# A change to a kernel

A Trainium2 kernel in raw Bass. Each change is traced through the code before it is run; then its result is given, and at the end why.

## The inputs

From the reference program:

~~~python
kernel_name = 'mk_decoder_postln_d2_seqx_r8_d99d10'
~~~

The reference program's inputs, by name, type and shape:

~~~text
x: float32 [64, 128, 128]
ctx_1024: float32 [64, 77, 128]
fside_BxSxS2_0: float32 [64, 128, 77]
mask_BxSxS2_ik1: int32 [64, 128, 77]
L0_attn_fw_Win: float32 [128, 512]
L0_attn_fw_convw: float32 [256, 4]
L0_attn_fw_convb: float32 [256]
L0_attn_fw_Wx: float32 [256, 40]
L0_attn_fw_Wdt: float32 [8, 256]
L0_attn_fw_bdt: float32 [256]
L0_attn_fw_Alog: float32 [256, 16]
L0_attn_fw_D: float32 [256]
L0_attn_fw_Wout: float32 [256, 128]
L0_attn_bw_Win: float32 [128, 512]
L0_attn_bw_convw: float32 [256, 4]
L0_attn_bw_convb: float32 [256]
L0_attn_bw_Wx: float32 [256, 40]
L0_attn_bw_Wdt: float32 [8, 256]
L0_attn_bw_bdt: float32 [256]
L0_attn_bw_Alog: float32 [256, 16]
L0_attn_bw_D: float32 [256]
L0_attn_bw_Wout: float32 [256, 128]
L0_attn_fwn_w: float32 [128]
L0_attn_fwn_b: float32 [128]
L0_attn_fin_w: float32 [128]
L0_attn_fin_b: float32 [128]
L0_attn_ff_W1: float32 [128, 256]
L0_attn_ff_b1: float32 [256]
L0_attn_ff_W2: float32 [256, 128]
L0_attn_ff_b2: float32 [128]
L0_xattn_wq_k: float32 [128, 128]
L0_xattn_wq_b: float32 [128]
L0_xattn_wk_k: float32 [128, 128]
L0_xattn_wk_b: float32 [128]
L0_xattn_wv_k: float32 [128, 128]
L0_xattn_wv_b: float32 [128]
L0_xattn_wo_k: float32 [128, 128]
L0_xattn_wo_b: float32 [128]
L0_ffn_ln1_g: float32 [128]
L0_ffn_ln1_b: float32 [128]
L0_ffn_ln2_g: float32 [128]
L0_ffn_ln2_b: float32 [128]
L0_ffn_wq: float32 [128, 128]
L0_ffn_bq: float32 [128]
L0_ffn_wk: float32 [128, 128]
L0_ffn_bk: float32 [128]
L0_ffn_wv: float32 [128, 128]
L0_ffn_bv: float32 [128]
L0_ffn_wo: float32 [128, 128]
L0_ffn_bo: float32 [128]
L0_ffn_gate_w: float32 [128, 8]
L0_ffn_gate_b: float32 [8]
L0_ffn_w1: float32 [8, 128, 512]
L0_ffn_b1: float32 [8, 512]
L0_ffn_w2: float32 [8, 512, 128]
L0_ffn_b2: float32 [8, 128]
L1_attn_Wq: float32 [128, 128]
L1_attn_Wk: float32 [128, 128]
L1_attn_Wv: float32 [128, 128]
L1_attn_Wo: float32 [128, 128]
L1_attn_qn_w: float32 [8]
L1_attn_kn_w: float32 [8]
L1_xattn_wq_w: float32 [128, 128]
L1_xattn_wq_b: float32 [128]
L1_xattn_wk_w: float32 [128, 128]
L1_xattn_wk_b: float32 [128]
L1_xattn_wv_w: float32 [128, 128]
L1_xattn_wv_b: float32 [128]
L1_xattn_wo_w: float32 [128, 128]
L1_xattn_wo_b: float32 [128]
L1_ffn_clip_x: float32 [1]
L1_ffn_clip_down: float32 [1]
L1_ffn_w_gate: float32 [352, 128]
L1_ffn_w_up: float32 [352, 128]
L1_ffn_w_down: float32 [128, 352]
~~~

## The kernel

This version passes the check below. Parts that the changes do not touch are left out, as marked.

~~~python
from contextlib import ExitStack
import numpy as np
import concourse.bass as bass
from concourse import mybir
F32 = mybir.dt.float32
BF16 = mybir.dt.bfloat16
I32 = mybir.dt.int32
ALU = mybir.AluOpType
ACT = mybir.ActivationFunctionType
AX = mybir.AxisListType
P = 128
B, S, D = 64, 128, 128
S2 = 77
H, DH = 16, 8
GB = 4
NG = B // GB
GT = GB * S
# ... lines 18 to 21 left out
        self.sem, self.per = sem, per
    def at(self, t, j=0):
        v = t * self.per + j
        return max(v, 0) if isinstance(v, int) else v
class Chain:
    def __init__(self, sem):
        self.sem, self.base, self.n = sem, 0, 0
    def start(self, base):
        self.base, self.n = base, 0
    def next(self):
        self.n += 1
        return self.base + self.n
def looped(eng, sem, turns, per, prologue, body, tail):
    chain = Chain(sem)
    prologue(eng, chain)
    base = chain.n
    chain.start(base)
    body(eng, chain, 0)
    base += chain.n
    with eng.Fori(1, turns - 1) as i:
        chain.start((i - 1) * per + base)
        body(eng, chain, i)
    assert chain.n == per, chain.n
    base += (turns - 2) * per
    chain.start(base)
    body(eng, chain, turns - 1)
    chain.start(base + chain.n)
    tail(eng, chain)
def attention(nc, const, banks, tag, x_in, x_out, wq, wk, wv, wo, scale, bq=None, bk=None, bv=None, bo=None,
              ctx=None, mask=None, gate=None, ln=None, rms=None, normed=True):
    sk = S if ctx is None else S2
    kt = GB * sk
    PARTS = 3
# ... lines 55 to 66 stand in the diff
        slot = {"x": -8, "qt": -7, "kt": -6, "qn": -3, "kn": -2, "v": 3}
        later = {"v": 1, "high": 0, "middle": 1, "squares": 0, "root": 1, "norm": 2}
    elif ln is not None:
        slot, later = {"x": -5, "q": -4, "k": -3, "v": 3}, {"v": 3, "high": 1, "middle": 2}
    else:
        slot, later = {"x": -7, "q": -5, "c": -4, "k": -3, "v": 3}, {"v": 3, "high": 1, "middle": 2}
    out_at = 3 if ctx is None else 2
    uses = sorted(slot, key=lambda u: slot[u])
    NU = len(uses)
    nu = {u: n for n, u in enumerate(uses)}
    Q, K = ("qn", "kn") if rms else ("q", "k")
    part_slot = (slot[Q], slot[K])
    LOADS = 1 + (ctx is not None) + (mask is not None)
    def due(z, now, i, l, last):
        g = 2 * i + l + (1 if z >= 0 else 2)
        return now == z % 16 and not (last and g >= NG), g, (1 - l if z >= 0 else l)
    with ExitStack() as st:
        def sb(name, shape, dt=F32):
            return st.enter_context(nc.sbuf_tensor(f"{tag}_{name}", shape, dt))
        def sem(name, per=1):
            return Count(nc.alloc_semaphore(f"{tag}_{name}"), per)
        dram_q = nc.dram_tensor(f"{tag}_q_parts", (2, PARTS, P, GT), BF16, kind="Internal").ap()
# ... lines 89 to 96 left out
        cx = sb("cx", [P, GB, D]) if ctx is not None else None
# ... lines 98 to 100 left out
        gp = sb("gp", [P, 2, GB, S2]) if gate is not None else None
        xn = sb("xn", [P, GB, D]) if ln is not None else None
        xT = sb("xT", [P, GT])
        cT = sb("cT", [P, kt]) if ctx is not None else xT
        qf = sb("qf", [P, 2, GT])
        qr = sb("qr", [P, 2, GT])
        qp = sb("qp", [P, 2, PARTS, GT], BF16)
        qtok = sb("qtok", [P, 2, GB, D]) if rms else None
        sq = sb("sq", [P, 2, GB * D]) if rms else None
        ms = sb("ms", [P, 3, 2, GB * H]) if rms else None
        eps = sb("eps", [P, 1]) if rms else None
        Qs = sb("Qs", [P, 2, H, GT], BF16)
        Ks = sb("Ks", [P, 2, H, kt], BF16)
        vS = sb("vS", [P, 2, GB, D])
        vB = sb("vB", [P, 2, H, VT])
        sm = sb("sm", [P, 2, H, S2]) if mask is not None else None
        den = sb("den", [P, 8, H]) if gate is not None else None
        nm = sb("nm", [P, 2, 3, H])
        nmp = sb("nmp", [P, 2, PARTS, H], BF16)
        nmT = sb("nmT", [P, 2, S], BF16)
        pT = sb("pT", [P, 2, H, S])
        ou = sb("ou", [P, 2, S])
        rden = sb("rden", [P, H])
        on = sb("on", [P, D])
        oT = sb("oT", [P, S])
        r = sb("r", [P, 2, D])
        stat = sb("stat", [P, 2, 8])
        var = sb("var", [P, 2, 2])
        lst = sb("lst", [P, GB, 8]) if ln is not None else None
        lvar = sb("lvar", [P, 2, GB]) if ln is not None else None
        s_w = sem("weights"); s_setup = sem("setup"); s_zero = sem("zeroed"); s_xp = sem("x_loaded"); s_xr = [sem(f"residual_loaded{l}", 16) for l in range(2)]
        s_xpfree = sem("x_used"); s_pb = sem("proj_written", NU); s_pf = sem("proj_evacuated", NU)
        s_hi = sem("hi_ready", 2); s_r1 = sem("rest1_ready", 2)
        s_mid = sem("mid_ready", 2); s_lo = sem("lo_ready", 2)
        s_ps = sem("parts_stored", 16 * (PARTS + 1)); s_stk = [sem(f"stack_loaded{l}", 16 * FILLS) for l in range(2)]
# ... lines 136 to 142 stand in the diff
        s_ot = sem("out_turned"); s_on = sem("out_normed"); s_o2 = sem("out_turned_back"); s_oT = sem("oT")
        s_y = sem("y"); s_r = sem("residual"); s_v = sem("var"); s_pw = sem("pow"); s_xo = sem("x_done") if normed else s_r
        s_xb = sem("residual_biased"); s_store = sem("stored"); s_bq = sem("q_bias_scaled"); s_dve = nc.alloc_semaphore(f"{tag}_dve_done")
        s_pool = nc.alloc_semaphore(f"{tag}_pool_chain")
        s_step = nc.alloc_semaphore(f"{tag}_passed")
        s_use = s_st if gate is None else s_S
# ... lines 149 to 155 stand in the diff
        o_g = x_out.rearrange("(g b) t d -> g t b d", b=GB)
# ... lines 157 to 162 stand in the diff
        def _(sp):
            n = 0
            def load_w(dst, src):
                sp.dma_start(dst, src).then_inc(s_w.sem, 16)
            for j, t in enumerate((wq, wk, wv, wo)):
                load_w(w[:, j, :], t)
            for j, t in enumerate((bq, bk)):
                if t is not None:
                    load_w(bqk[:, j:j + 1], t.rearrange("(d a) -> d a", a=1))
            if rms:
                for j, t in enumerate(rms):
                    load_w(bqk[:, j:j + 1], t)
            if bv is not None:
                load_w(bvb[:], bv.rearrange("(a d) -> a d", a=1).to_broadcast([P, D]))
# ... lines 177 to 181 left out
            def load_x(g, par):
# ... lines 183 to 185 left out
                if ctx is not None:
                    sp.dma_start(cx[0:S2], ctx.rearrange("(g b) t d -> g t b d", b=GB)[g]).then_inc(s_xp.sem, 16)
                if mask is not None:
                    sp.dma_start(mi[:], mask.rearrange("(g b) t d -> g t b d", b=GB)[g]).then_inc(s_xp.sem, 16)
            def load_gate(g, par):
                if gate is not None:
                    sp.wait_ge(s_pg.sem, s_pg.at((g - 1) * GB))
                    sp.sem_inc(s_step, 1)
                    sp.dma_start(gp[:, par], gate.rearrange("(g b) t d -> g t b d", b=GB)[g]).then_inc(s_gp[par].sem, 16)
            def save_parts(g, par):
                def save(dst, src):
                    sp.dma_start(dst.rearrange("a p t -> p a t"), src).then_inc(s_ps.sem, 16)
                sp.wait_ge(s_lo.sem, s_lo.at(g, 1))
                save(dram_q[par], qp[:, 0])
                sp.wait_ge(s_lo.sem, s_lo.at(g, 2))
                at = 0
                for part, times in enumerate(K_TIMES):
                    save(dram_k[par, at:at + times], qp[:, 1, part:part + 1, 0:kt].to_broadcast([P, times, kt]))
                    at += times
            def fill_stack(g, par):
                def fill(stack_rows, parts):
                    sp.dma_start(stack_rows.rearrange("p h t -> p (h t)"),
                                 parts.rearrange("a (d h) t -> (a d) (h t)", d=DH)).then_inc(s_stk[par].sem, 16)
                sp.wait_ge(s_ps.sem, s_ps.at(g + 1))
# ... lines 210 to 215 stand in the diff
                sp.wait_ge(s_store.sem, s_store.at((g - 1) * 16))
                sp.sem_inc(s_step, 1)
                sp.dma_start(xr[:, par], x_g[g]).then_inc(s_xr[par].sem, 16)
            def store(g, par):
                sp.wait_ge(s_xo.sem, s_xo.at((g + 1) * GB))
                sp.sem_inc(s_step, 1)
                sp.dma_start(o_g[g], xr[:, par]).then_inc(s_store.sem, 16)
            def turn(i, first=False, last=False):
                for l in range(2):
                    g = 2 * i + l
                    if not last:
                        load_x(g + 2, l)
                    if not (last and l):
                        save_parts(g + 1, 1 - l)
# ... lines 230 to 239 left out
            sp.wait_ge(s_zero.sem, NZ)
# ... lines 241 to 249 left out
        def _(pe):
# ... lines 251 to 255 left out
            def prep(u, g, par):
                use(g, u)
                if u == "x":
# ... lines 259 to 262 left out
                    for b in range(GB):
                        src = xn[:, b, :] if ln is not None else xp[:, par, b, :]
                        ins = pe.transpose(bankP[:, b * S:(b + 1) * S], src, ident[:])
                if u == "c":
                    for b in range(GB):
                        ins = pe.transpose(bankP[:, b * S2:(b + 1) * S2], cx[0:S2, b, :], ident[0:S2, 0:S2])
# ... lines 269 to 276 left out
                if u in ("qn", "kn"):
                    t = 0 if u == "qn" else 1
                    pe.wait_ge(s_qn.sem, s_qn.at(g, t + 1))
                    for b in range(GB):
                        ins = pe.transpose(bankP[:, b * S:(b + 1) * S], qtok[:, t, b, :], ident[:])
                if u == "v":
                    for b in range(GB):
                        ins = pe.matmul(bankP[0:sk, b * D:(b + 1) * D], cT[:, b * sk:(b + 1) * sk], w[:, 2, :],
                                        start=True, stop=True)
                done(ins)
            def scores(i, lb, c):
                b, l, q = 8 * i + lb, lb // GB, lb % GB
                if c == 0 and q == 0:
                    pe.wait_ge(s_stk[l].sem, s_stk[l].at(i + 1))
                    if mask is not None:
                        pe.wait_ge(s_neg.sem, s_neg.at(2 * i + l + 1))
                pe.wait_ge(s_read.sem, s_read.at(b, c + 1 - 2))
                if mask is not None:
                    o = bankS[c % 2][:, 0:4 * sk].rearrange("p (h k) -> p h k", h=4)
                    for part in range(2):
                        pe.matmul(o, hide[:, part, :], hidden[:, l, q, :].unsqueeze(1).to_broadcast([P, 4, S2]),
                                  start=(part == 0), stop=False)
                for h in range(4):
                    hh = 4 * c + h
                    ins = pe.matmul(bankS[c % 2][:, h * sk:(h + 1) * sk], Qs[:, l, hh, q * S:(q + 1) * S],
                                    Ks[:, l, hh, q * sk:(q + 1) * sk], start=(mask is None), stop=(mask is None or h == 3))
                ins.then_inc(s_S.sem, 1)
            def turn_max(b, lb):
                pe.wait_ge(s_nmp.sem, s_nmp.at(b + 1))
                pe.wait_ge(s_r.sem, s_r.at(b - 3))
# ... lines 307 to 322 stand in the diff
                pe.wait_ge(s_ev.sem, s_ev.at(b, c + 1 - 2))
                for h in range(4):
                    ins = pe.transpose(bankT[c % 2][0:sk, h * S:(h + 1) * S], sm[:, lb % 2, 4 * c + h, :], ident[:])
                ins.then_inc(s_tw.sem, 1)
            def values(b, lb, c):
                if c == 0:
                    pe.wait_ge(s_ou.sem, s_ou.at(b))
                    pe.wait_ge(s_vb.sem, s_vb.at(b + 1))
                if gate is not None:
                    pe.wait_ge(s_ev.sem, s_ev.at(b, c + 1))
                else:
                    pe.wait_ge(s_e.sem, s_e.at(b, c + 1))
                half = c // 2
                for j in range(4):
# ... lines 337 to 339 left out
            def turn_out(b):
# ... lines 341 to 343 left out
                for half in range(2):
                    ins = pe.transpose(bankY[:, half * VW:(half + 1) * VW], ou[:, half, :], ident[:])
                ins.then_inc(s_ot.sem, 1)
            def turn_back(b):
                pe.wait_ge(s_on.sem, s_on.at(b + 1))
                pe.transpose(bankY[:, 0:S], on[:], ident[:]).then_inc(s_o2.sem, 1)
            def out(b):
                pe.wait_ge(s_oT.sem, s_oT.at(b + 1))
                pe.wait_ge(s_r.sem, s_r.at(b))
                if gate is None:
                    pe.wait_ge(s_nmT.sem, s_nmT.at(min(b + 4, B) if isinstance(b, int) else b + 4))
                pe.matmul(bankM[:, 0:D], oT[:], w[:, 3, :], start=True, stop=True).then_inc(s_y.sem, 1)
            def step(i, lb, c, live):
                b = 8 * i + lb
                if live(0):
                    scores(i, lb, c)
# ... lines 360 to 372 stand in the diff
                    turn_out(b - 3)
                if c == out_at and live(4):
                    out(b - 4)
                if c == 3 and live(3):
                    turn_back(b - 3)
            def slots(i, lb, c, last):
                for u in uses:
                    now, g, par = due(slot[u], 4 * (lb % GB) + c, i, lb // GB, last)
                    if now:
                        prep(u, g, par)
            def turn(i, first=False, last=False):
                for lb in range(8):
                    for c in range(4):
                        step(i, lb, c, lambda k: not (first and lb < k))
# ... lines 387 to 391 left out
            pe.wait_ge(s_zero.sem, NZ)
# ... lines 393 to 402 left out
        def _(act):
# ... lines 404 to 410 left out
            def prep(u, g, par):
# ... lines 412 to 422 left out
                if u in ("q", "k", "qn", "kn"):
# ... lines 424 to 426 left out
                    k = {"scale": scale} if t == 0 else {}
                    if rms:
                        k = {"scale": bqk[:, t:t + 1]}
                    elif bias is not None:
                        k["bias"] = bqk[:, t:t + 1]
                    evac(g, u, qf[:, t, 0:n], bankP[:, 0:n], **k)
            def root(g):
                act.wait_ge(s_ms.sem, s_ms.at(g + 1))
                act.wait_ge(s_qn.sem, s_qn.at(g))
                act.activation(ms[:, 1], ms[:, 0], ACT.Sqrt, scale=1.0 / DH, bias=eps[:]).then_inc(s_rt.sem, 1)
            def exp(b, lm, c):
                p = lm % 2
                act.wait_ge(s_pv.sem, s_pv.at(b - 2, c + 1))
# ... lines 440 to 445 stand in the diff
                if c == 0:
                    act.wait_ge(s_tw.sem, s_tw.at(b - 1))
                    act.sem_inc(s_step, 1)
                for h in range(4 * c, 4 * c + 4):
                    ins = act.activation(sm[:, lm % 2, h, :], bankS[c % 2][:, (h - 4 * c) * S2:(h - 4 * c + 1) * S2], ACT.Exp, bias=nm[:, lm % 2, 0, h:h + 1],
                                         accum_out=den[:, lm, h:h + 1])
                ins.then_inc(s_e.sem, 1)
            def step(i, lb, c, live):
                b = 8 * i + lb
                if c == 0 and live(3):
                    act.wait_ge(s_pv.sem, s_pv.at(b - 3 + 1))
                    act.wait_ge(s_ot.sem, s_ot.at(b - 3))
                    act.activation(ou[:].rearrange("p a t -> p (a t)"), bankO[:, 0:2 * S], ACT.Copy).then_inc(s_ou.sem, 1)
                if gate is not None:
                    if c == 0 and live(1):
                        exp_rows(b - 1, (lb - 1) % 8, 3)
# ... lines 462 to 475 stand in the diff
                    if u != "v" and now:
                        prep(u, g, par)
                if rms:
                    now, g, par = due(slot["kt"] + later["root"], 4 * (lb % GB) + c, i, lb // GB, last)
                    if now:
                        root(g)
            def turn(i, first=False, last=False):
                for lb in range(8):
                    for c in range(4):
                        step(i, lb, c, lambda k: not (first and lb < k))
                        slots(i, lb, c, last)
            for g in range(2):
                for u in uses:
                    if rms and u == "qn":
                        root(g)
                    if u != "v" and (g == 0 or slot[u] < 0):
                        prep(u, g, g)
            turn(0, first=True)
            with act.Fori(1, TURNS - 1) as i:
                turn(i)
            turn(TURNS - 1, last=True)
            for k in range(TAIL):
                for c in range(4):
# ... lines 499 to 507 stand in the diff
            dve.wait_ge(s_setup.sem, 1)
            def front_stats(v, ch, g, par):
                v.wait_ge(s_xp.sem, (g + 1) * 16 * LOADS)
                v.wait_ge(s_xn.sem, s_xn.at(g))
                for b in range(GB):
                    ins = v.bn_stats(lst[:, b, 0:6], xp[:, par, b, :])
                ins.then_inc(ch.sem, 1)
                v.wait_ge(ch.sem, ch.next())
                v.sem_inc(s_step, 1)
                for b in range(GB):
                    ins = v.bn_aggr(lst[:, b, 6:8], lst[:, b, 0:6])
                ins.then_inc(ch.sem, 1)
                v.wait_ge(ch.sem, ch.next())
# ... lines 521 to 538 left out
            def squares(v, ch, g, t):
                v.wait_ge(s_sq.sem, s_sq.at(g, t + 1))
                v.wait_ge(s_rt.sem, s_rt.at(g))
                v.tensor_reduce(ms[:, 0, t, :].rearrange("p (b h) -> p b h", h=H),
                                sq[:, t, :].rearrange("p (b d h) -> p b h d", d=DH, h=H), AX.X, ALU.add).then_inc(s_ms.sem, 1)
            def rms_norm(v, ch, g):
# ... lines 545 to 547 left out
                for t in range(2):
                    v.wait_ge(s_pf.sem, s_pf.at(g, nu["qt" if t == 0 else "kt"] + 1))
                    q4 = qtok[:, t].rearrange("p b (d h) -> p b d h", d=DH)
                    v.tensor_tensor(q4, q4, ms[:, 2, t, :].rearrange("p (b h) -> p b h", h=H).unsqueeze(2).to_broadcast([P, GB, DH, H]), ALU.mult).then_inc(s_qn.sem, 1)
# ... lines 552 to 560 left out
            def value_rows(v, ch, g, par):
                v.wait_ge(s_pb.sem, s_pb.at(g, nu["v"] + 1))
                v.wait_ge(s_vb.sem, s_vb.at((g - 1) * GB))
                src = bankP[0:sk, :].rearrange("p (b d) -> p b d", b=GB)
                if bv is not None:
                    ins = v.tensor_tensor(vS[0:sk, par], src, bvb[0:sk, :].unsqueeze(1).to_broadcast([sk, GB, D]), ALU.add)
                else:
                    ins = v.tensor_copy(vS[0:sk, par], src)
# ... lines 569 to 582 left out
            def maximum(v, ch, b, lb, c):
                l, q, p = lb // GB, lb % GB, lb % 2
                v.wait_ge(s_S.sem, s_S.at(b, c + 1))
                if c == 0 and gate is None:
                    v.wait_ge(s_T.sem, s_T.at(b - 1))
                src = bankS[c % 2][:, 0:4 * sk].rearrange("p (h k) -> p h k", h=4)
                ready = s_Sf if mask is None else s_mx
                v.tensor_reduce(nm[:, p, 0, 4 * c:4 * c + 4], src, AX.X, ALU.max, negate=True).then_inc(ready.sem, 1)
            def split_maxima(v, ch, b, lb):
                p = lb % 2
                v.wait_ge(s_Sf.sem, s_Sf.at(b, 4))
                v.tensor_copy(nmp[:, p, 0, :], nm[:, p, 0, :]).then_inc(ch.sem, 1)
                v.wait_ge(ch.sem, ch.next())
                v.tensor_tensor(nm[:, p, 1, :], nm[:, p, 0, :], nmp[:, p, 0, :], ALU.subtract).then_inc(ch.sem, 1)
                v.wait_ge(ch.sem, ch.next())
# ... lines 598 to 606 stand in the diff
                v.wait_ge(s_pv.sem, s_pv.at(b - 2, c + 1))
                v.tensor_copy(pT[0:sk, lm % 2, 4 * c:4 * c + 4, :].rearrange("p h t -> p (h t)"), bankT[c % 2][0:sk, :]).then_inc(s_ev.sem, 1)
            def weighted(v, ch, b, lm):
                v.wait_ge(s_ot.sem, s_ot.at(b + 1))
                v.wait_ge(s_o2.sem, s_o2.at(b))
                o = bankY[:, 0:2 * VW].rearrange("p (h c) -> p h c", c=VC)
                if gate is not None:
                    v.wait_ge(s_e.sem, s_e.at(b + 1))
                v.reciprocal(rden[:], o[:, :, DH] if gate is None else den[:, lm, :].rearrange("p (a u j) -> p a j u", a=2, u=2)).then_inc(ch.sem, 1)
                v.wait_ge(ch.sem, ch.next())
                v.tensor_tensor(heads(on[:]), o[:, :, 0:DH], rden[:].unsqueeze(2).to_broadcast([P, H, DH]),
                                ALU.mult).then_inc(s_on.sem, 1)
            def add_residual(v, ch, b, lm, loaded, biased):
                v.wait_ge(s_y.sem, s_y.at(b + 1))
                if lm % GB == 0 and bo is None:
                    v.wait_ge(s_xr[lm // GB].sem, loaded)
                if lm % GB == 0 and bo is not None:
                    v.wait_ge(s_xb.sem, s_xb.at(biased))
                xrow = xr[:, lm // GB, lm % GB, :]
# ... lines 626 to 628 left out
                rr = r[:, lm % 2, :]
# ... lines 630 to 632 left out
                v.bn_stats(stat[:, lm % 2, 0:6], rr).then_inc(ch.sem, 1)
                v.wait_ge(ch.sem, ch.next())
                v.sem_inc(s_step, 1)
                v.bn_aggr(stat[:, lm % 2, 6:8], stat[:, lm % 2, 0:6]).then_inc(ch.sem, 1)
                v.wait_ge(ch.sem, ch.next())
                v.tensor_scalar(var[:, lm % 2, 0:1], stat[:, lm % 2, 7:8], EPS, None, ALU.add).then_inc(s_v.sem, 1)
            def norm(v, ch, b, lm):
                v.wait_ge(s_pw.sem, s_pw.at(b + 1))
                v.tensor_scalar(xr[:, lm // GB, lm % GB, :], r[:, lm % 2, :], stat[:, lm % 2, 6:7], var[:, lm % 2, 1:2],
                                ALU.subtract, ALU.mult).then_inc(s_xo.sem, 1)
            def step(v, ch, i, lb, c, live):
                b = 8 * i + lb
                if live(0):
                    maximum(v, ch, b, lb, c)
# ... lines 647 to 653 stand in the diff
                    if c > 0 and live(1):
                        weights_copied(v, ch, b - 1, (lb - 1) % 8, c - 1)
                if c == 1 and normed and live(5):
                    norm(v, ch, b - 5, (lb - 5) % 8)
                if c == 2 and live(3):
                    weighted(v, ch, b - 3, (lb - 3) % 8)
                if c == 3 and live(4):
                    t, lm = i + (lb - 4) // 8, (lb - 4) % 8
                    add_residual(v, ch, b - 4, lm, (t + 1) * 16, 2 * t + lm // GB + 1)
            def prologue(v, ch):
                for g in range(2):
                    for z, f in work:
                        if g == 0 or z < 0:
                            f(v, ch, g, g)
# ... lines 668 to 680 left out
            of_seq = (4 if gate is None else 1) + (2 if normed else 0)
# ... lines 682 to 684 left out
        def _(pool):
# ... lines 686 to 691 left out
            if gate is None:
# ... lines 693 to 701 left out
            if mask is not None:
                for part in range(2):
                    pool.wait_ge(s_pool, n)
                    pool.memset(hide[:, part, :], 0.0).then_inc(s_pool, 1)
                    pool.wait_ge(s_pool, n + 1)
                    pool.affine_select(out=hide[:, part, :], in_=hide[:, part, :], compare_op=ALU.not_equal, fill=-MASK[1 + part], base=0,
                                       pattern=[[-1, P]], channel_multiplier=1).then_inc(s_pool, 1)
# ... lines 709 to 711 left out
            pool.memset(Qs[:], 0.0).then_inc(s_zero.sem, 1)
            def front(g):
                if ln is not None:
                    pool.wait_ge(s_ln.sem, s_ln.at(g + 1))
                    pool.wait_ge(s_xn.sem, s_xn.at(g))
                    pool.tensor_tensor(lvar[:, 1, :], lvar[:, 0, :], half_pow[:, 0:GB], ALU.pow).then_inc(s_lp.sem, 1)
# ... lines 718 to 733 left out
            turned = "c" if ctx is not None else "x"
# ... lines 735 to 738 left out
            def spread(i, b, lm):
                l, q, p = lm // GB, lm % GB, lm % 2
# ... lines 741 to 745 left out
                src = vS[0:sk, l, q, :].rearrange("p (a j u d) -> p a u j d", a=2, u=2, d=DH)
                for half in range(2):
                    for u in range(2):
                        ins = pool.tensor_copy(columns(vB[0:sk, p], half, u, 0, DH), src[:, half, u])
                ins.then_inc(s_vb.sem, 1)
            def gated(b, lm, c, loaded):
                pool.wait_ge(s_e.sem, s_e.at(b, c + 1))
                if c == 0 and lm % GB == 0:
                    pool.wait_ge(s_gp[lm // GB].sem, loaded)
                ws = sm[:, lm % 2, 4 * c:4 * c + 4, :]
                pool.tensor_tensor(ws, ws, gp[:, lm // GB, lm % GB, :].unsqueeze(1).to_broadcast([P, 4, S2]), ALU.mult).then_inc(s_pg.sem, 1)
            def step(i, lb, c, live):
                b = 8 * i + lb
                if gate is not None:
                    if c < 2 and live(1):
                        gated(b - 1, (lb - 1) % 8, c + 2, None)
                    if c >= 2 and live(0):
                        gated(b, lb, c - 2, (i + 1) * 16)
                if c == 1 and lb % GB == 0 and bo is not None and live(1):
# ... lines 765 to 768 left out
                if c == 1 and live(1):
                    spread(i if lb else i - 1, b - 1, (lb - 1) % 8)
                if c == 0 and normed and live(5):
                    lm = (lb - 5) % 8
                    pool.wait_ge(s_v.sem, s_v.at(b - 5 + 1))
                    pool.wait_ge(s_xo.sem, s_xo.at(b - 5 - 1))
                    pool.tensor_tensor(var[:, lm % 2, 1:2], var[:, lm % 2, 0:1], half_pow[:, 0:1], ALU.pow).then_inc(s_pw.sem, 1)
# ... lines 776 to 794 left out
def experts(nc, const, banks, x, x1, y, a):
# ... lines 796 to 804 left out
    ident, half_pow = const["ident"], const["half_pow"]
    g_, b_, gw, gb, w1, b1, w2, b2 = [a["L0_ffn_" + n] for n in
                                      ("ln2_g", "ln2_b", "gate_w", "gate_b", "w1", "b1", "w2", "b2")]
    with ExitStack() as st:
        def sb(name, shape, dt=F32):
            return st.enter_context(nc.sbuf_tensor(f"moe_{name}", shape, dt))
        def sem(name, per=1):
            return Count(nc.alloc_semaphore(f"moe_{name}"), per)
# ... lines 813 to 856 left out
        s_zero = sem("rows_zeroed")
# ... lines 858 to 868 left out
        s_step = nc.alloc_semaphore("moe_passed")
# ... lines 870 to 874 left out
        block = st.enter_context(nc.Block())
# ... lines 876 to 880 left out
        def _(sp):
# ... lines 882 to 902 left out
            for z in range(GB):
                sp.dma_start(in_z[z], zero[:]).then_inc(s_zero.sem, 16)
# ... lines 905 to 937 left out
        def _(pe):
            pe.wait_ge(s_set.sem, 1)
            pe.wait_ge(s_wf.sem, 16 * NWF)
            def front(g, l):
# ... lines 942 to 945 left out
                for b in range(GB):
                    ins = pe.transpose(banks[l][:, b * S:(b + 1) * S], hs[:, l, b, 0:D], ident[:])
# ... lines 948 to 969 left out
            def turn_rows(i, l):
# ... lines 971 to 975 left out
                for b in range(GB):
                    ins = pe.transpose(banks[l][:, b * P:(b + 1) * P], hs[:, l, b, 0:D], ident[:])
# ... lines 978 to 1002 left out
            def turn(i, last=False):
                for l in range(2):
                    q = 2 * i + l
                    for j in range(GB):
                        if j + 1 < GB:
                            mids(q, l, j + 1)
                        elif not (last and l):
# ... lines 1010 to 1233 left out
        def _(pool):
# ... lines 1235 to 1244 left out
            then(pool.affine_select(out=below[:], in_=below[:], compare_op=ALU.is_gt, fill=0.0, base=0,
                                    pattern=[[1, P]], channel_multiplier=-1))
            then(pool.iota(full[:], [[P, TILES]], base=0, channel_multiplier=0, allow_small_or_imprecise_dtypes=True))
            then(pool.iota(number[:], [[1, SORTED]], base=0, channel_multiplier=0, allow_small_or_imprecise_dtypes=True))
            then(pool.iota(token[:].rearrange("p g b -> p (g b)"), [[P, TILES]], base=1, channel_multiplier=1, allow_small_or_imprecise_dtypes=True))
            then(pool.iota(spare[:].rearrange("p q b -> p (q b)"), [[P, SORTED]], base=B * S + 1, channel_multiplier=1, allow_small_or_imprecise_dtypes=True))
# ... lines 1251 to 1254 left out
            def powers(s_in, s_mid_, s_out, g, l):
                pool.wait_ge(s_in.sem, s_in.at(g + 1))
                pool.sem_inc(s_step, 1)
                pool.tensor_tensor(scl[:, g, 0, :], nv[:, l, 0, :], half_pow[:, 0:GB], ALU.pow).then_inc(s_mid_.sem, 1)
# ... lines 1259 to 1268 left out
            pool.wait_ge(s_zero.sem, 16 * GB)
# ... lines 1270 to 1301 left out
def mamba(nc, const, banks, x, y, a):
    DI, NS, RANK, CK, NC = 256, 16, 8, 4, 2
# ... lines 1304 to 1312 left out
    ident, half_pow = const["ident"], const["half_pow"]
# ... lines 1314 to 1349 left out
    ACT_AT = ({1: ["xT"], 12: ["c0"], 13: ["o"], 14: ["z0"], 16: ["o_norm", "c1"], 19: ["xd", "z1"], 21: ["dt0"], 25:
               ["dt1", "exp", "yT"], 27: ["log"], 29: ["m1"], 30: ["move"], 31: ["m0"]},
              {2: ["xT"], 3: ["f"], 8: ["f_norm"], 12: ["c1"], 14: ["c0"], 15: ["f_out"], 16: ["z0"], 18: ["z1",
               "xd"], 22: ["dt0"], 23: ["dt1"], 24: ["exp"], 26: ["log", "o"], 31: ["move", "o_norm"]})
# ... lines 1354 to 1359 left out
    def side(at, g, d, k):
        for what in at[d].get(k, []):
            name = what.split(":")[0]
            kind = name if name in PREP else ("o" if name in LAST else ("f" if name[0] == "f" and name != "far" else name))
            if kind in ("u", "move", "exp", "log", "split", "e", "dtu", "dt", "far"):
# ... lines 1365 to 1369 left out
    with ExitStack() as st:
        def sb(name, shape, dt=F32):
            return st.enter_context(nc.sbuf_tensor(f"m_{name}", shape, dt))
        def sem(name, per=1):
            return Count(nc.alloc_semaphore(f"m_{name}"), per)
# ... lines 1375 to 1422 left out
        s_u = sem("u"); s_tz = [sem(f"tanh_gate{c}") for c in range(NC)]; s_sz = sem("gate", 2); s_xd = sem("xd")
# ... lines 1424 to 1426 left out
        s_ab = sem("abs", 4); s_z = sem("exp_abs"); s_w1 = sem("one_plus"); s_ln = sem("log"); s_e = sem("correction")
# ... lines 1428 to 1438 left out
        turned_by = (ident, flip)
        convw = Bb[:, 0, 0:4, :].rearrange("p a t -> p (a t)")
        decays = (banks[0], dA[:, 0, :], banks[1], dA[:, 1, :])
        block = st.enter_context(nc.Block())
# ... lines 1443 to 1516 left out
        def _(pe):
# ... lines 1518 to 1520 left out
            def piece(at, what, n, g, l, d):
                name, _, part = what.partition(":")
                part = int(part or 0)
                k, m = at(name)
                o = banks[k]
                if part == 0:
# ... lines 1527 to 1534 left out
                if name in ("c0", "c1"):
                    if part == 0:
                        pe.wait_ge(s_pf[6].sem, s_pf[6].at(at("xT")[1] + 1))
                    ins = pe.matmul(o, wck[:, d, part, c * P:(c + 1) * P], xTp[:, :, part:part + S], start=(part == 0),
                                    stop=(part == CK - 1))
                    end = part == CK - 1
                if name in ("z0", "z1"):
                    ins = pe.matmul(o, win[:, d, DI + c * P:DI + (c + 1) * P], xTp[:, :, PADS:], start=True, stop=True)
                if name == "xd":
                    pe.wait_ge(s_u.sem, s_u.at(n + 1))
                    ins = pe.matmul(o[0:XM, :], wx[:, d, part, :], u[:, d, part, :], start=(part == 0), stop=(part == NC - 1))
                    end = part == NC - 1
# ... lines 1547 to 1549 left out
                if name == "o":
                    if part == 0:
                        ins = pe.matmul(o, turned_by[d][:], xg[:, l].rearrange("p b d -> p (b d)"), start=True, stop=False)
                    else:
                        pe.wait_ge(s_yz.sem, s_yz.at(n + 1))
                        for b in (2 * part - 2, 2 * part - 1):
# ... lines 1556 to 1558 left out
                    end = part == 2
                if name == "yT":
                    if part == 0:
                        pe.wait_ge(s_nrm.sem, s_nrm.at(2 * g + 2))
                        pe.sem_inc(s_step, 1)
                    for b in (2 * part, 2 * part + 1):
                        pe.matmul(o[:, b * S:(b + 1) * S], nrm[:, 0, b, :], ident[:], start=True, stop=False)
                        ins = pe.matmul(o[:, b * S:(b + 1) * S], nrm[:, 1, b, :], flip[:], start=False, stop=True)
                    end = part == 1
# ... lines 1568 to 1570 left out
                if name == "f":
                    if part == 0:
                        pe.wait_ge(s_md.sem, s_md.at(g + 1))
                    for b in (2 * part, 2 * part + 1):
                        for c in range(NC):
                            pe.matmul(o[:, b * D:(b + 1) * D], md[:, c, b * S:(b + 1) * S], w2[:, c, :], start=(c == 0), stop=False)
                        ins = pe.matmul(o[:, b * D:(b + 1) * D], yTb[:, b * S:(b + 1) * S], ident[:], start=False, stop=True)
                    end = part == 1
# ... lines 1579 to 1586 left out
            def add(n, k):
# ... lines 1588 to 1591 left out
                pe.matmul(banks[4 + c], ident[:], h[:, k % RING, :], start=(s == 0), stop=(s == NS - 1)).then_inc(s_ya.sem, 1)
# ... lines 1593 to 1598 left out
            def unit(g, l, d):
                n = 2 * g + d
                begins = not (isinstance(g, int) and n == 0)
                for k in range(SL):
# ... lines 1603 to 1606 left out
                    elif begins:
# ... lines 1608 to 1625 left out
        def _(act):
# ... lines 1627 to 1639 left out
            def prep(at, n, d, what):
# ... lines 1641 to 1680 left out
                if what == "exp":
# ... lines 1682 to 1685 left out
                if what == "log":
                    act.wait_ge(s_e.sem, s_e.at(n + 1))
# ... lines 1688 to 1698 left out
            def forward(at, g, l, what):
# ... lines 1700 to 1712 left out
                elif what == "f":
# ... lines 1714 to 1726 left out
            def work(at, what, g, l, d):
                if what == "o":
                    output(at, g if d else g - 1, 1 - d)
                elif what == "o_norm":
                    normed(nrm[:, 1 - d], nrm[:, 1 - d], 0, 2 * g + d - 1).then_inc(s_nrm.sem, 1)
                elif what in FF or what[:2] == "f_":
# ... lines 1733 to 1744 left out
            for what in ("xT", "c1", "c0", "z0", "z1", "xd", "move", "dt0", "dt1", "exp", "log"):
# ... lines 1746 to 1751 left out
        def _(dve):
            def prep(v, ch, at, n, d, what):
# ... lines 1754 to 1780 left out
                if what == "e":
                    v.wait_ge(s_w1.sem, s_w1.at(n + 1))
                    v.scalar_tensor_tensor(cc[:], tu[:], 1.0, cc[:], ALU.subtract, ALU.subtract).then_inc(s_e.sem, 1)
# ... lines 1784 to 1847 left out
            def work(v, ch, at, what, i, g, l, d):
                if what in LAST:
                    post(v, ch, at, 2 * g + d - 1, g if d else g - 1, 1 - d, what)
                elif what[:2] == "f_":
# ... lines 1852 to 1854 left out
            def unit(v, ch, i, g, l, d):
                n = 2 * g + d
                for k in range(SL):
# ... lines 1858 to 1860 left out
                    elif not (isinstance(g, int) and n == 0):
# ... lines 1862 to 1876 left out
        def _(pool):
# ... lines 1878 to 1887 left out
            then(pool.affine_select(out=flip[:], in_=flip[:], compare_op=ALU.not_equal, fill=1.0, base=-(P - 1),
                                    pattern=[[1, P]], channel_multiplier=1))
            then(pool.memset(selC[:], 0.0))
            for part in range(3):
                then(pool.affine_select(out=selC[:], in_=selC[:], compare_op=ALU.not_equal, fill=1.0, base=-32 * part,
                                        pattern=[[-1, NS], [0, P]], channel_multiplier=1))
# ... lines 1894 to 1910 left out
            def power(j, n):
                pool.wait_ge(s_var[j].sem, s_var[j].at(n + 1))
                pool.tensor_tensor(ovar[:, j, 1, :], ovar[:, j, 0, :], half_pow[:, 0:GB], ALU.pow).then_inc(s_pw[j].sem, 1)
# ... lines 1914 to 1922 left out
            def work(what, g, d):
# ... lines 1924 to 1926 left out
                elif what == "o_pow":
                    power(0, n - 1)
                elif what == "f_pow":
                    power(1, g - 1)
                elif what == "out_pow":
# ... lines 1932 to 1949 left out
def quantized(nc, const, banks, x, y, a):
    I = 352
# ... lines 1952 to 1957 left out
    ident, identb, ones_row, half_pow = const["ident"], const["identb"], const["ones_row"], const["half_pow"]
    with ExitStack() as st:
        def sb(name, shape, dt=F32):
            return st.enter_context(nc.sbuf_tensor(f"q_{name}", shape, dt))
        def sem(name, per=1):
            return Count(nc.alloc_semaphore(f"q_{name}"), per)
# ... lines 1964 to 2008 left out
        s_pool = nc.alloc_semaphore("q_pool_setup"); s_step = nc.alloc_semaphore("q_passed")
# ... lines 2010 to 2018 left out
        block = st.enter_context(nc.Block())
# ... lines 2020 to 2037 left out
        def _(pe):
            def spread(n):
                pe.wait_ge(s_top.sem, s_top.at(0, n + 1))
                pe.transpose(bankD[0:1, 0:P], top[:, n:n + 1] if n < 2 else wscale[:, 2 * IC:2 * IC + 1], ident[:]).then_inc(s_tt.sem, 1)
                pe.wait_ge(s_t1.sem, s_t1.at(0, n + 1))
                pe.matmul(bankD[:, P:P + (1 if n < 2 else D)], ones_row[:], top1[:, n:n + 1] if n < 2 else drow[:],
                          start=True, stop=True).then_inc(s_tb.sem, 1)
            pe.wait_ge(s_wq.sem, s_wq.at(1))
            for c in range(2 * IC):
                ins = pe.transpose(bankAb[:, c * P:(c + 1) * P], wq[:, c, :], identb[:])
            ins.then_inc(s_wt.sem, 1)
            pe.wait_ge(s_wT.sem, s_wT.at(0, 1))
            for c in range(IC):
                n = P if c < 2 else IL
                ins = pe.transpose(bankAb[0:n, c * P:(c + 1) * P], wdq[:, c * P:c * P + n], identb[:])
# ... lines 2053 to 2055 left out
            def turned(g):
# ... lines 2057 to 2059 left out
                for b in range(GB):
                    ins = pe.transpose(bankAb[:, b * S:(b + 1) * S], xqb[:, b * S:(b + 1) * S], identb[:])
# ... lines 2062 to 2274 left out
        def _(pool):
# ... lines 2276 to 2285 left out
            def scales(g, l):
                pool.wait_ge(s_ov.sem, s_ov.at(g + 1))
                pool.sem_inc(s_step, 1)
                pool.tensor_tensor(osc[:, g, 0, :], ovar[:, l, 0, :], half_pow[:, 0:GB], ALU.pow).then_inc(s_pw.sem, 1)
                pool.wait_ge(s_pw.sem, s_pw.at(g + 1))
                pool.sem_inc(s_step, 1)
                pool.tensor_tensor(osc[:, g, 1, :], osc[:, g, 0, :], ovar[:, l, 1, :], ALU.mult).then_inc(s_op.sem, 1)
            add(0, 0)
            add(1, 1)
            scales(0, 0)
            with pool.Fori(1, TURNS) as i:
                for l in range(2):
                    add(2 * i + l, l)
                    scales(2 * i + l - 1, 1 - l)
            scales(NG - 1, 1)
def constants(nc, st, banks):
# ... lines 2302 to 2308 stand in the diff
        @block.gpsimd
# ... lines 2310 to 2328 stand in the diff
        return [a[pre + n] for n in names]
    def mamba_stage(x, y):
        mamba(nc, const, banks, x, y, a)
    def cross0(x, y):
        attention(nc, const, banks, "x0", x, y, *of("L0_xattn_", "wq_k", "wk_k", "wv_k", "wo_k"), root8,
                  *of("L0_xattn_", "wq_b", "wk_b", "wv_b", "wo_b"), ctx=a["ctx_1024"], mask=a["mask_BxSxS2_ik1"],
                  gate=a["fside_BxSxS2_0"])
    def front_attention(x, y):
        attention(nc, const, banks, "f0", x, y, *of("L0_ffn_", "wq", "wk", "wv", "wo"), root8,
                  *of("L0_ffn_", "bq", "bk", "bv", "bo"), ln=of("L0_ffn_", "ln1_g", "ln1_b"), normed=False)
    def attention1(x, y):
        attention(nc, const, banks, "a1", x, y, *of("L1_attn_", "Wq", "Wk", "Wv", "Wo"), DH ** -0.5,
                  rms=of("L1_attn_", "qn_w", "kn_w"))
    def cross1(x, y):
        attention(nc, const, banks, "x1", x, y, *of("L1_xattn_", "wq_w", "wk_w", "wv_w", "wo_w"), root8,
                  *of("L1_xattn_", "wq_b", "wk_b", "wv_b", "wo_b"), ctx=a["ctx_1024"])
    def quantized_stage(x, y):
        quantized(nc, const, banks, x, y, a)
    run = {"M": mamba_stage, "X": cross0, "N": attention1, "Y": cross1, "Q": quantized_stage}
    with ExitStack() as st:
        banks = [st.enter_context(nc.psum_tensor(f"bank{n}", [P, 512], F32))[:] for n in range(8)]
        const = constants(nc, st, banks)
        x = a["x"]
        for n, stage in enumerate(stages):
            y = out if n == len(stages) - 1 else nc.dram_tensor(f"x_stage{n}", (B, S, D), F32, kind="Internal").ap()
            if stage == "F":
# ... lines 2355 to 2357 left out
                with nc.cleanup_on_exit():
                    experts(nc, const, banks, x, x1, y, a)
# ... lines 2360 to 2370 left out
def kernel(**inputs):
# ... lines 2372 to 2375 left out
    for name, value in inputs.items():
# ... lines 2377 to 2379 left out
        if name in TILED:
            v = np.repeat(v, H).reshape(P, 1)
        if name in BY_WIDTH:
            v = v.reshape(-1, H, DH)[:, HEADS].swapaxes(1, 2).reshape(v.shape)
# ... lines 2384 to 2393 left out
~~~

## The check

Each version is built for the chip and then run in the instruction-level simulator with its race detector on. The run must end, and the outputs must be finite and agree with the reference within bounds. A version can fail by a data race, a semaphore race, a deadlock, NaN or inf, wrong values, a read of memory that it has not written, or a refusal by the build. The simulator fills memory that was never written with NaN and refuses most reads of bytes that still belong to an earlier tile.

## Change 1, to the kernel above

~~~diff
--- before.py
+++ after.py
@@ -55,12 +55,14 @@
     K_TIMES = (3, 2, 1)
     Q_ROWS = (0, 8 * DH, 10 * DH)
     K_ROWS = ((0, 0, 3), (8 * DH, 3, 6))
-    FILLS = len(Q_ROWS) + len(K_ROWS)
+    MAX_ROW = 96
+    FILLS = len(Q_ROWS) + len(K_ROWS) + (gate is None)
+    T_AT = 3
     VC, VT = 16, 32
     VW = H // 2 * VC
     TURNS = NG // 2
     TAIL = 6
-    ident, identb, ones_row, sel = const["ident"], const["identb"], const["ones_row"], const["sel"]
+    ident, identb = const["ident"], const["identb"]
     half_pow = const["half_pow"]
     norm_at = (-8, -7)
     if rms:
@@ -136,7 +138,7 @@
         s_ln = sem("front_var", 1); s_lp = sem("front_pow", 1); s_xn = sem("front_norm", 1)
         s_neg = sem("neg_ready"); s_sq = sem("squares", 2); s_ms = sem("sums_of_squares", 2); s_rt = sem("roots"); s_qn = sem("qk_normed", 2)
         s_S = sem("scores", 4); s_Sf = sem("scores_used", 4); s_nmp = sem("max_parts"); s_T = sem("max_transposed")
-        s_nmT = sem("max_rows"); s_st = sem("shifted", 4); s_e = sem("exp", 4)
+        s_nmT = sem("max_rows"); s_mr = [sem(f"max_rows_placed{p}", 16) for p in range(2)]; s_st = sem("shifted", 4); s_e = sem("exp", 4)
         s_gp = [sem(f"gate_loaded{l}", 16) for l in range(2)]; s_tw = sem("weights_turned", 4); s_ev = sem("weights_copied", 4)
         s_mx = sem("row_maxima", 4) if mask is not None else None
         s_pg = sem("gated", 4); s_vb = sem("values_spread"); s_pv = sem("pv", 4); s_ou = sem("pv_evacuated")
@@ -149,7 +151,7 @@
         s_read = s_Sf if gate is None else s_e
         bankS, bankT, bankO, bankP, bankM, bankY = banks[0:2], banks[2:4], banks[4], banks[5], banks[6], banks[7]
         bankMb = bankM.bitcast(BF16)
-        NZ = 2 + (gate is None) + (sk < P)
+        NZ = 3 + (sk < P)
         NW = sum(1 for t in (bq, bk, bv, bo) if t is not None) + 4 + (2 if ln is not None else 0) + (2 if rms else 0)
         block = st.enter_context(nc.Block())
         x_g = x_in.rearrange("(g b) t d -> g t b d", b=GB)
@@ -157,6 +159,10 @@
         def columns(t, half, u, lo, n):
             c = 2 * half + u
             return t[:, 4 * c:4 * c + 4, u * VC + lo:u * VC + lo + n]
+        def turned_chunk(c):
+            return (1, c - T_AT) if c >= T_AT else (2, c - T_AT + 4)
+        def placed(i, lb):
+            return s_mr[lb % 2].sem, s_mr[lb % 2].at(4 * (i + lb // 8) + lb % 8 // 2 + 1)
         def heads(t):
             return t.rearrange("p (h d) -> p h d", h=H)
         @block.sync
@@ -210,6 +216,8 @@
                 sp.wait_ge(s_use.sem, s_use.at((g - 1) * GB))
                 for row, parts in zip(Q_ROWS, K_TIMES):
                     fill(Qs[row:row + parts * DH, par], dram_q[par, 0:parts])
+                if gate is None:
+                    sp.dma_start(Qs[MAX_ROW:MAX_ROW + PARTS, par], Qs[MAX_ROW + PARTS:MAX_ROW + 2 * PARTS, par]).then_inc(s_stk[par].sem, 16)
                 for row, lo, hi in K_ROWS:
                     fill(Ks[row:row + (hi - lo) * DH, par], dram_k[par, lo:hi])
             def residual(g, par):
@@ -307,16 +315,15 @@
                 pe.sem_inc(s_step, 1)
                 pe.transpose(bankMb[0:PARTS * H, 0:S], nmp[:, lb % 2].rearrange("p a h -> p (a h)"),
                              identb[:]).then_inc(s_T.sem, 1)
-            def shifted(b, lb, c):
+            def shifted(b, lb, c, rows):
                 l, q = lb // GB, lb % GB
-                pe.wait_ge(s_nmT.sem, s_nmT.at(b + 1))
+                pe.wait_ge(*rows)
                 pe.wait_ge(s_e.sem, s_e.at(b, c + 1 - 2))
                 for h in range(4):
                     hh = 4 * c + h
                     o = bankT[c % 2][0:sk, h * S:(h + 1) * S]
-                    pe.matmul(o, Ks[:, l, hh, q * sk:(q + 1) * sk], Qs[:, l, hh, q * S:(q + 1) * S],
-                              start=True, stop=False)
-                    ins = pe.matmul(o, sel[:, hh, 0:sk], nmT[:, lb % 2, :], start=False, stop=True)
+                    ins = pe.matmul(o, Ks[:, l, hh, q * sk:(q + 1) * sk], Qs[:, l, hh, q * S:(q + 1) * S],
+                                    start=True, stop=True)
                 ins.then_inc(s_st.sem, 1)
             def turn_weights(b, lb, c):
                 pe.wait_ge(s_pg.sem, s_pg.at(b, c + 1))
@@ -360,13 +367,12 @@
                 if gate is not None:
                     if live(1):
                         turn_weights(b - 1, (lb - 1) % 8, c)
-                elif c == 0:
-                    if live(2):
-                        shifted(b - 2, (lb - 2) % 8, 3)
-                    if live(1):
+                else:
+                    k, chunk = turned_chunk(c)
+                    if live(k):
+                        shifted(b - k, (lb - k) % 8, chunk, placed(i, lb - k))
+                    if c == 0 and live(1):
                         turn_max(b - 1, (lb - 1) % 8)
-                elif live(1):
-                    shifted(b - 1, (lb - 1) % 8, c - 1)
                 if live(2):
                     values(b - 2, (lb - 2) % 8, c)
                 if c == 1 and live(3):
@@ -440,6 +446,11 @@
                 act.wait_ge(s_st.sem, s_st.at(b, c + 1))
                 src = bankT[c % 2][0:sk, :]
                 act.activation(pT[0:sk, p, 4 * c:4 * c + 4, :].rearrange("p h t -> p (h t)"), src, ACT.Exp).then_inc(s_e.sem, 1)
+            def place_rows(b, lm, rows):
+                act.wait_ge(s_nmT.sem, s_nmT.at(b + 1))
+                act.sem_inc(s_step, 1)
+                q = lm % GB
+                act.dma_start(Qs[MAX_ROW:MAX_ROW + PARTS, lm // GB, :, q * S:(q + 1) * S], nmT[0:PARTS * H, lm % 2, :]).then_inc(rows, 16)
             def exp_rows(b, lm, c):
                 act.wait_ge(s_mx.sem, s_mx.at(b, c + 1))
                 act.sem_inc(s_step, 1)
@@ -462,14 +473,15 @@
                     if c > 0 and live(0):
                         exp_rows(b, lb, c - 1)
                 else:
-                    if c == 0 and live(2):
-                        exp(b - 2, (lb - 2) % 8, 3)
-                    if c > 0 and live(1):
-                        exp(b - 1, (lb - 1) % 8, c - 1)
+                    k, chunk = turned_chunk(c)
+                    if live(k):
+                        exp(b - k, (lb - k) % 8, chunk)
                 if c == 0 and live(4):
                     act.wait_ge(s_o2.sem, s_o2.at(b - 4 + 1))
                     act.wait_ge(s_y.sem, s_y.at(b - 4))
                     act.activation(oT[:], bankY[:, 0:S], ACT.Copy).then_inc(s_oT.sem, 1)
+                if c == 0 and live(1) and gate is None:
+                    place_rows(b - 1, (lb - 1) % 8, placed(i, lb - 1)[0])
             def slots(i, lb, c, last):
                 for u in uses:
                     now, g, par = due(slot[u], 4 * (lb % GB) + c, i, lb // GB, last)
@@ -499,9 +511,8 @@
                     step(TURNS, k, c, lambda n: k < n)
         @block.vector
         def _(dve):
-            dve.memset(Ks[:], 0.0).then_inc(s_zero.sem, 1)
-            if gate is None:
-                dve.memset(nmT[:], 0.0).then_inc(s_zero.sem, 1)
+            dve.memset(Ks[0:MAX_ROW], 0.0).then_inc(s_zero.sem, 1)
+            dve.memset(Ks[MAX_ROW:P], 1.0 if gate is None else 0.0).then_inc(s_zero.sem, 1)
             if sk < P:
                 dve.memset(pT[:], 0.0).then_inc(s_zero.sem, 1)
             dve.wait_ge(s_w.sem, 16 * NW)
@@ -598,9 +609,9 @@
                 v.tensor_copy(nmp[:, p, 1, :], nm[:, p, 1, :]).then_inc(ch.sem, 1)
                 v.wait_ge(ch.sem, ch.next())
                 v.tensor_tensor(nmp[:, p, 2, :], nm[:, p, 1, :], nmp[:, p, 1, :], ALU.subtract).then_inc(s_nmp.sem, 1)
-            def maxima_rows(v, ch, b, lm):
+            def maxima_rows(v, ch, b, lm, rows):
                 v.wait_ge(s_T.sem, s_T.at(b + 1))
-                v.wait_ge(s_st.sem, s_st.at(b - 1))
+                v.wait_ge(*rows)
                 v.tensor_copy(nmT[0:PARTS * H, lm % 2, :], bankMb[0:PARTS * H, 0:S]).then_inc(s_nmT.sem, 1)
             def weights_copied(v, ch, b, lm, c):
                 v.wait_ge(s_tw.sem, s_tw.at(b, c + 1))
@@ -647,7 +658,7 @@
                     if c == 3 and gate is None:
                         split_maxima(v, ch, b, lb)
                 if c == 0 and live(1) and gate is None:
-                    maxima_rows(v, ch, b - 1, (lb - 1) % 8)
+                    maxima_rows(v, ch, b - 1, (lb - 1) % 8, placed(i, lb - 3))
                 if gate is not None:
                     if c == 0 and live(2):
                         weights_copied(v, ch, b - 2, (lb - 2) % 8, 3)
@@ -2302,7 +2313,6 @@
     ident = st.enter_context(nc.sbuf_tensor("ident", [P, P], F32))
     identb = st.enter_context(nc.sbuf_tensor("identb", [P, P], BF16))
     ones_row = st.enter_context(nc.sbuf_tensor("ones_row", [1, P], F32))
-    sel = st.enter_context(nc.sbuf_tensor("sel", [P, H, P], BF16))
     half_pow = st.enter_context(nc.sbuf_tensor("half_pow", [P, 4 * GB], F32))
     s = nc.alloc_semaphore("constants")
     with nc.Block() as block:
@@ -2310,19 +2320,15 @@
         def _(pool):
             pool.memset(ident[:], 0.0).then_inc(s, 1)
             pool.memset(identb[:], 0.0).then_inc(s, 1)
-            pool.memset(sel[:], 0.0).then_inc(s, 1)
             pool.memset(ones_row[:], 1.0).then_inc(s, 1)
             pool.memset(half_pow[:], -0.5).then_inc(s, 1)
-            pool.wait_ge(s, 5)
+            pool.wait_ge(s, 4)
             pool.affine_select(out=ident[:], in_=ident[:], compare_op=ALU.not_equal, fill=1.0, base=0,
                                pattern=[[-1, P]], channel_multiplier=1).then_inc(s, 1)
             pool.affine_select(out=identb[:], in_=identb[:], compare_op=ALU.not_equal, fill=1.0, base=0,
                                pattern=[[-1, P]], channel_multiplier=1).then_inc(s, 1)
-            for part in range(3):
-                pool.affine_select(out=sel[:], in_=sel[:], compare_op=ALU.not_equal, fill=1.0, base=-part * H,
-                                   pattern=[[-1, H], [0, P]], channel_multiplier=1).then_inc(s, 1)
-                pool.wait_ge(s, 8 + part)
-    return {"ident": ident, "identb": identb, "ones_row": ones_row, "sel": sel, "half_pow": half_pow}
+            pool.wait_ge(s, 6)
+    return {"ident": ident, "identb": identb, "ones_row": ones_row, "half_pow": half_pow}
 def build(nc, a, out, stages="MXFNYQ"):
     root8 = float(1.0 / np.sqrt(8.0))
     def of(pre, *names):
~~~

### Trace

1. Hunks in diff order.
- Names: `MAX_ROW = 96`, `FILLS` 6 without a gate, `T_AT = 3`; `ones_row` and `sel` are no longer fetched in `attention`.
- New `s_mr` pair, 16 per DMA; `NZ = 3 + (sk < P)`.
- Helpers `turned_chunk` and `placed`.
- SP `fill_stack`: a copy of `Qs[99:102, par]` over `Qs[96:99, par]`, counted on `s_stk[par]`.
- PE `shifted`: one matmul per head, waiting on `rows`; new chunk schedule in `step`.
- ACT: `place_rows` DMA from `nmT` into `Qs`; `exp` on the same new schedule.
- DVE: `Ks` memset split at 96 with ones above; the `nmT` memset is gone; `maxima_rows` waits on `placed(i, lb - 3)`.
- `constants`: `sel` removed, waits 5 to 4 and last wait to 6.

2. Which rows of the stack are taken? `Q_ROWS` is 0, 64, 80 with 3, 2, 1 parts of 8 rows: 0-23, 64-79, 80-87. `K_ROWS` is 0-23 and 64-87. Rows 96-98 and 99-101 are free, and `pool.memset(Qs[:], 0.0)` makes them zero. `Ks[96:128]` is 1.0 without a gate. The product over 128 rows is therefore q·k plus rows 96-98 of `Qs`; rows 99-127 contribute zero times one. With a gate, the upper rows of `Ks` are 0.0 as before.

3. Do plain scores pick up an old maximum? `scores` also reads rows 96-98. For group g the zeroing DMA is one of six fills; PE waits `s_stk[l].at(i + 1)`, 96 per group, so all six have landed. The maxima of batch b are written only after `s_nmT` of b, which follows `s_T`, `s_nmp`, `s_Sf.at(b, 4)` and so all four score chunks of b. Scores of b+1 read other columns (q+1). Closed both ways for values.

4. Can the zeroing run over a live group? `sp.wait_ge(s_use.sem, s_use.at((g - 1) * GB))` is `s_st` at 16(g-1), meaning every shifted chunk of groups 0 to g-2 has completed. Each of those waited for its `s_mr`, so the placing DMAs have landed as well. Both the reads and the earlier writes of that parity precede it. The source rows 99-101 never change after the memset, and SP waits `s_zero` at `NZ`.

5. `NZ` count: `Qs` one, `Ks` two, `pT` one when sk is 77. Without a gate and with sk 128: 3. Gated: 3 + 1. The old formula counted `Qs`, `Ks` and, without a gate, `nmT`, so the hidden lines add no other. It agrees.

6. `placed` by hand. i=0, lb=0: 4·0+0+1 = 1 on parity 0, value 16. At lb=2 DVE handles batch 1 and asks lb-3 = -1: 4·(-1)+3+1 = 0, no wait. At lb=3 it handles batch 2 and asks lb 0: 16, the copy of batch 0, the same `nmT` slot. Middle, i=3, lb=0: ACT places batch 23, `placed(3, -1)` is 4·2+3+1 = 12, parity 1; batch 23 is the twelfth odd one. DVE asks for batch 21: 4·2+2+1 = 11. Tail, i=8, lb=0: batch 63 gives 32, value 512. All match.

7. Two DMAs in flight on one `s_mr`? The Trainium skill's DMA page warns that sharing a semaphore lets partial counts fill a wait. `place_rows` of b-1 waits `s_nmT.at(b)`, and the copy behind that waited for the full count of b-3. Only one per parity is in flight. The same wait protects the DMA's read of `nmT` from being overwritten, so dropping `s_st.at(b - 1)` loses nothing.

8. `nmT` without the memset: the DMA reads `nmT[0:PARTS * H]`, 48 rows, and the copy writes exactly those 48 from `bankMb[0:48]`. PE no longer reads `nmT`. No unwritten byte is read.

9. The DMA operand: destination `[3, 16, 128]`, source `[48, 128]`. Row a·16+h in the source is part a, head h, from `"p a h -> p (a h)"`; the destination enumerates a, h, t. The orders agree, with 6144 elements on each side and 256-byte runs. Each side takes its partition from dim 0, so the skill's warning on later dims stepping partitions does not apply. Would the build refuse unequal ranks with equal counts? No printed line shows a rank check; this stays a small open risk. The zeroing copy has equal shapes. ACT may issue HWDGE DMAs, and both ends are bf16.

10. Chunk schedule. c=3 gives (1, 0); c=0,1,2 give (2, 1), (2, 2), (2, 3). So batch b runs chunk 0 at step b+1 slot 3 and chunks 1-3 at step b+2 slots 0-2, in order. `values(b - 2, c)` at slot c needs `s_e.at(b - 2, c + 1)`: chunk 0 was turned one slot before, chunk c in slot c-1. ACT uses the same pair. `bankT[c % 2]` is guarded by `s_e.at(b, c + 1 - 2)`. In the tail, k=0 permits chunk 0 of batch 63, and k=1 permits its chunks 1-3.

11. A cycle? At step b slot 0, ACT blocks in `place_rows(b - 1)` on `s_nmT`. DVE needs `s_T` from `turn_max(b - 1)`, which PE issues after `scores(b, 0)` and `shifted(b - 2, 1)`; the latter needs the placement from ACT step b-1 and an earlier `s_e`. ACT has done `exp(b - 2, 1)` and the `ou` and `oT` copies before it blocks. DVE's `maximum(b, 0)` needs only `scores(b, 0)`. PE's `values(b - 2, 0)` comes after `turn_max` and needs `s_ou`, already given. At slot 3, `shifted(b - 1, 0)` waits for a DMA issued at slot 0.
The stack fill of group g needs batch 4g-5 fully shifted, at step 4g-3 slot 2, before scores at step 4g. SP's left-out order lines cannot be checked, but this moves the release by only two slots. No cycle appears.

12. Order seen by a race checker: `place_rows` waits, then does `sem_inc(s_step, 1)`, then issues, as other DMA issuers do. Writes to `Qs` columns q meet PE reads of columns other than q in byte-disjoint runs.

13. Constants: four memsets, wait 4, two selects, wait 6. Printed users take `ident`, `identb`, `ones_row`, `half_pow`. Removing `sel` frees 4 KiB. `Ks[96:128]` starts on a quadrant.

14. Weighing: no fault was found on the printed lines. The riskiest access is the ACT DMA into `Qs[96:99]` between plain and shifted scores. It is closed by `act.wait_ge(s_nmT.sem, s_nmT.at(b + 1))` before, `pe.wait_ge(*rows)` after, and `s_use` for the reset. What remains is the unequal operand shapes at the build. The forecast is a pass.

Verdict before the run: it passes the check (chance of passing: 83 in 100).

### Result

The version passed the check. It also gave the right result on a Trainium2 chip.

## Why change 1 passed

A near version failed with a semaphore race:

~~~text
SemaphoreRace: PE (I-29824) waits for semaphore $115 x1_stack_loaded0 >= 80, which can be met by SP (I-29574) (incremented it to 16), SP (I-29575) (incremented it to 32), SP (I-29576) (incremented it to 48), SP (I-29577) (incremented it to 64), SP (I-29578) (incremented it to 80) and also by SP (I-29575) (incremented it to 32), SP (I-29576) (incremented it to 48), SP (I-29577) (incremented it to 64), SP (I-29578) (incremented it to 80), SP (I-29579) (incremented it to 96): on hardware the wait may pass after either.
~~~

From that version to this one:

~~~diff
--- before.py
+++ after.py
@@ -57,5 +57,5 @@
     K_ROWS = ((0, 0, 3), (8 * DH, 3, 6))
     MAX_ROW = 96
-    FILLS = len(Q_ROWS) + len(K_ROWS) + (ctx is None)
+    FILLS = len(Q_ROWS) + len(K_ROWS) + (gate is None)
     T_AT = 3
     VC, VT = 16, 32
~~~

Without a gate, `fill_stack` now adds a sixth DMA, the reset of `Qs[MAX_ROW:MAX_ROW + PARTS, par]`, to three `Qs` fills and two `Ks` fills. `s_stk` counts 16 * `FILLS` per group, and PE waits `s_stk[l].at(i + 1)` before reading the stack. `FILLS = len(Q_ROWS) + len(K_ROWS) + (gate is None)` gives 6, so 96: the full count of all six.

The near version keyed the term on `ctx is None`. Stage x1 has a context and no gate, so it still issued six DMAs but got `FILLS` 5. The message shows that: PE waits `x1_stack_loaded0 >= 80`, while SP increments run on to 96, and it names two sets of five of the six DMAs that could satisfy the wait. In code order, one set leaves out the last `Ks` fill (I-29579) and the other the first `Qs` fill (I-29574).

The rule comes from the message, and the Trainium skill's DMA page supports it: DMAs in flight together on one semaphore finish independently, so only the full total shows that every one has landed. The stage with a gate (x0) has a context and issues five, so both conditions count it rightly; a1 and f0 have neither context nor gate, and both give 6.

The version also ran right on a chip. A chip run of the near version is not run.

The trace in hindsight. The forecast was right. Step 3 decided it: "96 per group, so all six have landed" matches the count that the near version got wrong, and step 1 tied the 6 to the missing gate. It did not ask whether the condition on `FILLS` matches the one on the DMA for each stage.

One statement in step 3 is too wide: "Scores of b+1 read other columns (q+1)". For q = 3 the next batch is q = 0 of the other `l`; those bytes are still disjoint.

Step 9 left open the unequal ranks of the `place_rows` operands; the pass settles that the build accepts them. Step 11 says that `maximum(b, 0)` "needs only `scores(b, 0)`", which is false: without a gate it also waits `s_T.at(b - 1)`, the transpose of batch b-2. PE issues that one step earlier, so no cycle follows. Step 11 also noted the left-out SP order; the simulator run ended, so no deadlock occurred there.

To carry over. When a change adds a DMA under a condition to a group counted on one semaphore, check that the per-group count uses that same condition, for every stage that calls the code.
